# A change to a kernel

A Trainium2 kernel in raw Bass. Each change is traced through the code before it is run; then its result is given, and at the end why.

## The inputs

From the reference program:

~~~python
kernel_name = 'mk_prb_d1_jaxref_r8_3e673c'
~~~

The reference program's inputs, by name, type and shape:

~~~text
L0_attn_x: float32 [8, 512, 128]
L0_attn_ln_g: float32 [128]
L0_attn_ln_b: float32 [128]
L0_attn_combine_w: float32 [128, 256]
L0_attn_combine_b: float32 [128]
L0_attn_f_in_w: float32 [512, 128]
L0_attn_f_conv_w: float32 [256, 4]
L0_attn_f_conv_b: float32 [256]
L0_attn_f_x_w: float32 [40, 256]
L0_attn_f_dt_w: float32 [256, 8]
L0_attn_f_dt_b: float32 [256]
L0_attn_f_A_log: float32 [256, 16]
L0_attn_f_D: float32 [256]
L0_attn_f_out_w: float32 [128, 256]
L0_attn_b_in_w: float32 [512, 128]
L0_attn_b_conv_w: float32 [256, 4]
L0_attn_b_conv_b: float32 [256]
L0_attn_b_x_w: float32 [40, 256]
L0_attn_b_dt_w: float32 [256, 8]
L0_attn_b_dt_b: float32 [256]
L0_attn_b_A_log: float32 [256, 16]
L0_attn_b_D: float32 [256]
L0_attn_b_out_w: float32 [128, 256]
L0_ffn_router_w: float32 [8, 128]
L0_ffn_gate_w: float32 [8, 352, 128]
L0_ffn_up_w: float32 [8, 352, 128]
L0_ffn_down_w: float32 [8, 128, 352]
~~~

## The kernel

This version passes the check below. Parts that the changes do not touch are left out, as marked.

~~~python
import concourse.bass as bass
from concourse import mybir
from contextlib import ExitStack
F32 = mybir.dt.float32
I32 = mybir.dt.int32
U32 = mybir.dt.uint32
ALU = mybir.AluOpType
ACT = mybir.ActivationFunctionType
AX_X = mybir.AxisListType.X
P = 128
NB, L, H = 8, 512, 128
KB = L // P
NBLK = NB * KB
DI, DS, DR, NTAP = 256, 16, 8, 4
NDBC = DR + 2 * DS
G, DD = 4, 32
R = DS // G
J = DI // DD
RH = 2
NSTEP = J * R // RH
UNITS = 2 * NB
E, IF, IFP = 8, 352, 384
NCH = IFP // P
NTILE = NBLK + E - 1
EPS = 1e-5
LAST = UNITS * NSTEP
NP = 3
NA, NH = 4, 8
LEAD = 3
SUM_LAG = 2
LATE = 2
NW = 3
C_ON_DVE = (LAST - 5, LAST - 3, LAST - 1)
C_ID, C_TRI, C_SEL, C_IOTA, C_THR, C_NOTFIRST, C_TILE = 0, 128, 256, 288, 296, 328, 584
C_END = C_TILE + NTILE
NCOL = 14
def front_step(v, k):
    s0 = NSTEP * (v - 1)
    return s0 + k if s0 or k > 8 else max(0, (k + 8) // 2)
def fronts(m, k):
    return [v for v in range(1, UNITS) if front_step(v, k) == m]
def ln_step(c, part):
    return (0, 1, 3, 5)[part] if c == 1 else 1 + 6 * (c - 2) + (0, 4, 9, 12)[part]
def norms(m, part):
    return [c for c in range(1, NB) if ln_step(c, part) == m]
R0 = ln_step(NB - 1, 3) + 2
F0 = R0 + 24
G0 = F0 + 3 * NTILE + 11
def tiles_at(m, k):
    n, off = divmod(m - F0 - k, 3)
    return [n] if off == 0 and 0 <= n < NTILE else []
def gather_step(b):
    return G0 + 4 * b if b >= NB - LATE else max(G0 + 4 * b, NSTEP * (2 * b + 2) + 10)
def gathers(m, k):
    return [b for b in range(NB) if gather_step(b) + k == m]
def late_step(b):
    return NSTEP * (2 * b + 2) + (7 if b < NB - 1 else 1)
def out_step(b, k):
    s0 = NSTEP * (2 * b + 1)
    if b < NB - 1:
        return s0 + NSTEP + (5, 6, 7, 8, 5, 12)[k]
    return s0 + (13, 13, 14, NSTEP + 4, 13, NSTEP + 4)[k]
STEPS = max(LAST + SUM_LAG, late_step(NB - 1) + 1, out_step(NB - 1, 5) + 1, gather_step(NB - 1) + 9)
def place(s):
    return s // 4, (s // 2) % 2, s % 2
def c_on_pool(m):
    return m + 1 - sum(x <= m for x in C_ON_DVE)
def c_on_dve(m):
    return sum(x <= m for x in C_ON_DVE)
def mamba_moe_kernel(nc, x, in_wT, conv_wT, x_wT, dt_wT, A_log, out_w, comb_wT, comb_b,
                     col_vectors, router_wT, gate_up, down, consts, out):
    ctx = ExitStack()
    with ctx:
        def sb(name, shape, dt=F32):
            return ctx.enter_context(nc.sbuf_tensor(name, shape, dt))
        def sem(name):
            return ctx.enter_context(nc.semaphore(name))
        def sems(name, n):
            return [sem(f"{name}{i}") for i in range(n)]
        def dram(name, shape, dt=F32):
            return nc.dram_tensor(name, shape, dt, kind="Internal").ap()
        xn_d = dram("xn_scratch", (NBLK * P, H))
        xn2_d = dram("xn2_scratch", (NBLK * P, H))
        base_d = dram("base_scratch", (NBLK * P, H))
        attn_d = dram("attn_scratch", (NBLK * P, H))
        sorted_d = dram("sorted_tokens", (NTILE * P, H))
        ffn_d = dram("sorted_ffn", (NTILE * P, H))
        delta_d = dram("delta_scratch", (2, DD, J, L))
        du_d = dram("du_scratch", (2, DD, J, L))
        dbc_d = dram("dbc_scratch", (2, NDBC, L))
        def by_batch(t, b):
            return t.rearrange("(b k p) h -> b p k h", b=NB, p=P)[b]
        cst = sb("cst", [P, C_END])
        ones = sb("ones", [P, P])
        neg_half = sb("neg_half", [P, KB])
        w_in = sb("w_in", [P, 2, NTAP + 1, DI])
        w_x = sb("w_x", [P, 2, 2, NDBC])
        w_dt = sb("w_dt", [DR, 2, DI])
        diag_D = sb("diag_D", [P, 2, 2, P])
        w_out = sb("w_out", [P, 2, 2, H])
        cols = sb("cols", [P, 16])
        A_sb = sb("A_sb", [P, 2, J, R])
        rw = sb("rw", [P, E])
        comb_bias = sb("comb_bias", [1, H])
        xn = sb("xn", [P, KB, H])
        xn2 = sb("xn2", [P, KB, H])
        stats = sb("stats", [P, KB, 6])
        moments = sb("moments", [P, KB, 2])
        moments2 = sb("moments2", [P, KB, 2])
        rstd = sb("rstd", [P, KB])
        rstd2 = sb("rstd2", [P, KB])
        xnT = sb("xnT", [P, L])
        xn2_in = sb("xn2_in", [P, KB, H])
        xpad = sb("xpad", [P, 2, L + 6])
        xi = sb("xi", [P, 2, 2, L])
        tmpA = sb("tmpA", [P, 2, L])
        tmpB = sb("tmpB", [P, 2, L])
        du = tmpB
        zs = sb("zs", [P, 2, 2, L])
        dbc = sb("dbc", [NDBC, L])
        delta_rep = sb("delta_rep", [P, NP, 2, L])
        du_rep = sb("du_rep", [P, NP, 2, L])
        B_rep = sb("B_rep", [P, 2, R, L])
        C_rep = sb("C_rep", [P, 2, R, L])
        dA = sb("dA", [P, NA, RH * L + 1])
        hs = sb("hs", [P, NH, RH * L])
        yg = sb("yg", [P, 2, 2, L])
        base_in = sb("base_in", [P, KB, H])
        gu_w = sb("gu_w", [P, NW, 2, IFP])
# ... lines 130 to 134 left out
        ys = sb("ys", [P, 2, H])
        fin = (sb("fin", [P, KB, H]), xn)
        attn_in = sb("attn_in", [P, 2, KB, H])
        xin = attn_in
        logits = sb("logits", [P, NBLK, E])
        pos_u = sb("pos_u", [P, NBLK], U32)
        ej_i = sb("ej_i", [P, NTILE], I32)
        small = sb("small", [P, 64])
        def bank(name):
            return ctx.enter_context(nc.psum_tensor(name, [P, 512], F32))
        Y = [bank("y0"), bank("y1")]
        FB = [bank("front0"), bank("front1")]
        MB = bank("mixed")
        GB, UB, TB = bank("gate"), bank("up"), bank("turn")
# ... lines 149 to 157 left out
        def conv_bias(d, h):
            return cols[:, 2 * d + h:2 * d + h + 1]
        def dt_bias(d, h):
            return cols[:, 4 + 2 * d + h:5 + 2 * d + h]
        def scratch(i, n=NBLK * E):
            return gu_w[:, i // 3, :, :].rearrange("p a b -> p (a b)")[:, (i % 3) * 256:(i % 3) * 256 + n]
        in_front, in_rest = sem("in_front"), sem("in_rest")
        in_x = sems("in_x", 2)
# ... lines 166 to 188 left out
        dve_const, dve_win, dve_cbias, dve_diag, dve_wout = sem("dve_const"), sem("dve_win"), sem("dve_cbias"), sem("dve_diag"), sem("dve_wout")
        dve_norm, dve_xn, dve_xn2 = sem("dve_norm"), sem("dve_xn"), sem("dve_xn2")
        dve_xi, dve_zs, dve_delta, dve_du, dve_first = sem("dve_xi"), sem("dve_zs"), sem("dve_delta"), sem("dve_du"), sem("dve_first")
        dve_mult, dve_scan, dve_C, dve_gated = sem("dve_mult"), sem("dve_scan"), sem("dve_C"), sem("dve_gated")
        dve_sum, dve_route, dve_half, dve_acted = sem("dve_sum"), sem("dve_route"), sem("dve_half"), sem("dve_acted")
        dve_fin, dve_late = sem("dve_fin"), sem("dve_late")
        pool_zero, pool_rstd, pool_base = sem("pool_zero"), sem("pool_rstd"), sem("pool_base")
        pool_delta, pool_du, pool_C = sem("pool_delta"), sem("pool_du"), sem("pool_C")
        N_PREFIX = 6
        N_POS, N_TILE_EXPERT = 19, 22
        def wait_delta(e, v, h):
            if v == 0:
                e.wait_ge(dve_delta, h + 1)
            else:
                e.wait_ge(pool_delta, 2 * (v - 1) + h + 1)
        def wait_du(e, v, h):
            if v == 0:
                e.wait_ge(dve_du, h + 1)
            else:
                e.wait_ge(pool_du, 2 * (v - 1) + h + 1)
        def wait_c(e, m):
            e.wait_ge(pool_C, c_on_pool(m))
            if c_on_dve(m):
                e.wait_ge(dve_C, c_on_dve(m))
        def wait_pair(e, q):
            if q == 0:
                e.wait_ge(act_first, 2)
                e.wait_ge(dve_first, 2)
            else:
                e.wait_ge(in_pair[q % NP], 32 * ((q - 1) // NP + 1 if q % NP else q // NP))
        def sync_program(e):
            e.dma_start(xin[:, 0, :, :], by_batch(x, 0)).then_inc(in_x[0], 16)
            e.dma_start(cwb.rearrange("p d k c -> p (d k c)"),
                        conv_wT.unsqueeze(0).broadcast_to([P, 2 * NTAP * DI])).then_inc(in_front, 16)
            e.dma_start(inw_t, in_wT).then_inc(in_front, 16)
            e.dma_start(cols[:, 0:NCOL], col_vectors).then_inc(in_front, 16)
            e.dma_start(cst[:, :], consts).then_inc(in_front, 16)
            def store_norm(c):
                e.wait_ge(dve_xn, c + 1)
                e.dma_start(by_batch(xn_d, c), xn[:, :, :]).then_inc(out_xn, 16)
                e.wait_ge(pool_base, c + 1)
                e.dma_start(by_batch(base_d, c), xin[:, c % 2, :, :]).then_inc(out_base[c % 2], 16)
            def store_norm2(c):
                e.wait_ge(dve_xn2, c + 1)
                e.dma_start(by_batch(xn2_d, c), xn2[:, :, :]).then_inc(out_xn2, 16)
            def store_dbc(v):
                e.wait_ge(act_dbc, v + 1)
                if v >= 2:
                    e.wait_ge(in_bc[v % 2], 32 * (v // 2))
                e.dma_start(dbc_d[v % 2], dbc[:, :]).then_inc(out_dbc, 16)
            def load_bc(v):
                k = v % 2
                e.wait_ge(out_dbc, 16 * (v + 1))
                if v >= 2:
                    e.wait_ge(dve_mult, NSTEP // 2 * (v - 1))
                    wait_c(e, NSTEP * (v - 1) - 1)
                for dst, row in ((B_rep, DR), (C_rep, DR + DS)):
                    e.dma_start(dst[:, k, :, :].rearrange("p r t -> p (r t)"),
                                dbc_d[k, row:row + DS, :].rearrange("(g r) t -> g (r t)", g=G)
                                .unsqueeze(1).broadcast_to([G, DD, R * L])).then_inc(in_bc[k], 16)
            def store_delta(v):
                k = v % 2
                for h in range(2):
                    wait_delta(e, v, h)
                    if v >= 2 and h == 0:
                        q = 4 * (v - 2) + 3
                        wait_pair(e, q)
                    e.dma_start(delta_d[k].rearrange("e j t -> j e t")[4 * h:4 * h + 4],
                                tmpA[:, h, :]).then_inc(out_delta[h], 16)
                    wait_du(e, v, h)
                    e.dma_start(du_d[k].rearrange("e j t -> j e t")[4 * h:4 * h + 4],
                                du[:, h, :]).then_inc(out_delta[h], 16)
            def load_pair(v, p):
                k, q = v % 2, 4 * v + p
                e.wait_ge(out_delta[p // 2], 32 * (v + 1))
                if q >= NP:
                    e.wait_ge(dve_scan, 4 * (q - NP) + 4)
                if q == 1:
                    e.wait_ge(dve_win, 4)
                for dst, src in ((delta_rep, delta_d), (du_rep, du_d)):
                    e.dma_start(dst[:, q % NP, :, :].rearrange("p j t -> p (j t)"),
                                src[k, :, 2 * p:2 * p + 2, :].rearrange("e j t -> e (j t)")
                                .unsqueeze(0).broadcast_to([G, DD, 2 * L])).then_inc(in_pair[q % NP], 16)
            store_norm(0)
            store_norm2(0)
            store_dbc(0)
            load_bc(0)
            store_delta(0)
            load_pair(0, 1)
            e.wait_ge(pool_zero, 1)
            flat = sorted_d.rearrange("(n p) h -> p n h", p=P)
            for n in range(0, NTILE, KB):
                w = min(KB, NTILE - n)
                e.dma_start(flat[:, n:n + w, :],
                            act_f[:, :, :].rearrange("p a c -> p (a c)")[:, 0:w * H].rearrange(
                                "p (n h) -> p n h", h=H)).then_inc(out_clear, 16)
            for m in range(STEPS):
                u, s = divmod(m, NSTEP)
                for c in norms(m, 0):
                    if c >= 2:
                        e.wait_ge(out_base[c % 2], 16 * (c // 2))
                    e.dma_start(xin[:, c % 2, :, :], by_batch(x, c)).then_inc(in_x[c % 2], 16)
                for c in norms(m, 2):
                    store_norm(c)
                for c in norms(m, 3):
                    store_norm2(c)
                for v in fronts(m, 12):
                    load_pair(v, 1)
                if s == 0 and u < UNITS:
                    load_pair(u, 2)
                if s == 4 and u < UNITS:
                    load_pair(u, 3)
                for v in fronts(m, 2):
                    store_dbc(v)
                for v in fronts(m, 3):
                    load_bc(v)
                for v in fronts(m, 8):
                    store_delta(v)
                for v in fronts(m, 10):
                    load_pair(v, 0)
                if s == 5 and u % 2 == 0 and u + 2 < UNITS:
                    b = (u + 2) // 2
                    e.wait_ge(out_xn2, 16 * (b + 1))
                    if b >= 2:
                        e.wait_ge(pe_x_turned, b)
# ... lines 314 to 320 left out
                for b in range(NB):
                    if out_step(b, 5) == m:
                        e.wait_ge(dve_sum, b + 1)
                        dst = out if b >= NB - LATE else attn_d
                        e.dma_start(by_batch(dst, b), base_in[:, :, :]).then_inc(out_attn, 16)
                for c in range(NB):
                    if R0 + 2 + 2 * c == m:
# ... lines 328 to 332 left out
                for n in tiles_at(m, 0):
# ... lines 334 to 341 left out
                    if n >= NW:
                        e.wait_ge(pe_down, n - NW + 1)
                    for dst, src in ((gu_w[:, w, :, :].rearrange("p a c -> p (a c)"), gate_up),
                                     (dn_w[:, w, :, :].rearrange("p a c -> p (a c)"), down)):
                        ex = e.value_load(ej_i[0:1, n:n + 1], min_val=0, max_val=E - 1)
                        e.dma_start(dst, src[bass.ds(ex, 1)].rearrange("a p c -> p (a c)")).then_inc(in_expert[w], 16)
                for n in tiles_at(m, 9):
                    e.wait_ge(act_ys, n + 1)
# ... lines 350 to 354 left out
                for b in gathers(m, 0):
                    if b < NB - LATE:
                        e.wait_ge(out_attn, 16 * (b + 1))
                        if b >= 2:
                            e.wait_ge(out_fin[b % 2], 16 * (b // 2))
                        else:
                            e.wait_ge(out_sort[b % 2], 256)
                        e.dma_start(attn_in[:, b % 2, :, :], by_batch(attn_d, b)).then_inc(in_attn[b % 2], 16)
# ... lines 363 to 365 left out
        def tensor_program(e):
            def turn_xn(c):
                e.wait_ge(dve_xn, c + 1)
                if c == 0:
                    e.wait_ge(in_front, 64)
                elif c == 1:
                    e.wait_ge(dve_first, 2)
                else:
                    e.wait_ge(act_logits, c)
                for k in range(KB):
                    i = e.transpose(TB[:, k * P:(k + 1) * P], xn[:, k, :], ident)
                i.then_inc(pe_xn_turned, 1)
            def router(c):
                e.wait_ge(act_xnT, c + 1)
                if c == 0:
                    e.wait_ge(in_rest, 112)
                for k in range(KB):
                    i = e.matmul(TB[:, k * E:(k + 1) * E], xnT[:, k * P:(k + 1) * P], rw[:, :], start=True, stop=True)
                i.then_inc(pe_logits, 1)
            def turn_x(b):
                src = xn2_in if b else xn2
                if b:
                    e.wait_ge(in_xn2, 16 * b)
                    e.wait_ge(act_dt, 4 * b)
                else:
                    e.wait_ge(dve_xn2, 1)
                for k in range(KB):
                    i = e.transpose(FB[0][:, k * P:(k + 1) * P], src[:, k, :], ident)
                i.then_inc(pe_x_turned, 1)
            def in_proj(v, h, part):
                b, d = divmod(v, 2)
                if part == 0:
                    e.wait_ge(act_xpad, b + 1)
                    if v == 0:
                        e.wait_ge(dve_win, 4)
                    elif h == 0 or d == 1:
                        e.wait_ge(act_dt, 2 * (v - 1) + h + 1)
                for k in range(2 * part, 2 * part + 2):
                    at = k if d == 0 else 2 * (NTAP - 1) - k
                    i = e.matmul(FB[1 - h][:, :], w_in[:, d, k, h * P:(h + 1) * P], xpad[:, b % 2, at:at + L],
# ... lines 406 to 408 left out
            def z_proj(v, h):
                b, d = divmod(v, 2)
                e.wait_ge(act_th, 2 * v + h + 1)
                e.matmul(FB[1 - h][:, :], w_in[:, d, NTAP, h * P:(h + 1) * P], xpad[:, b % 2, 3:3 + L],
                         start=True, stop=True).then_inc(pe_z, 1)
# ... lines 414 to 428 left out
            def dt_proj(v):
                d = v % 2
                e.wait_ge(act_dbc, v + 1)
                for h in range(2):
                    e.wait_ge(dve_zs, 2 * v + h + 1)
                    e.matmul(FB[1 - h][:, :], w_dt[:, d, h * P:(h + 1) * P], dbc[0:DR, :],
                             start=True, stop=True).then_inc(pe_dt, 1)
# ... lines 436 to 450 left out
            def skip_mm(u, h):
                i = 2 * u + h
                if i == 0:
                    e.wait_ge(dve_diag, 4)
                if i >= 2:
                    e.wait_ge(dve_gated, i - 1)
                e.matmul(Y[h][:, :], diag_D[:, u % 2, h, :], xi[:, u % 2, h, :],
                         start=True, stop=False, skip_group_check=True).then_inc(pe_D, 1)
            def sum_states(u, s):
                p, rh, jj = place(s)
                m, h = NSTEP * u + s, p // 2
                wait_c(e, m)
                for r in range(RH):
                    for w in range(2):
                        c = (2 * p + w) % 4
                        i = e.matmul(Y[h][c * DD:(c + 1) * DD, :], sel, hs[:, (m - 1 + w) % NH, r * L:(r + 1) * L],
                                     start=False, stop=(rh == 1 and r == RH - 1), skip_group_check=True)
                i.then_inc(pe_y, 1)
            def bias_mm(b):
                if b < NB - 1:
                    e.wait_ge(act_dbc, min(2 * b + 4, UNITS))
                else:
                    e.wait_ge(dve_sum, NB - 1)
                if b == 0:
                    e.wait_ge(dve_const, 1)
                e.matmul(MB[:, :].rearrange("p (k h) -> p k h", k=KB), ones[0:1, :],
                         comb_bias[:, :].unsqueeze(1).broadcast_to([1, KB, H]),
                         start=True, stop=False, skip_group_check=True)
            def out_mm(b, q):
                e.wait_ge(dve_gated, 4 * b + q + 1)
                for k in range(KB):
                    i = e.matmul(MB[:, k * H:(k + 1) * H], yg[:, q // 2, q % 2, k * P:(k + 1) * P],
                                 w_out[:, q // 2, q % 2, :], start=False, stop=(q == 3), skip_group_check=True)
                i.then_inc(pe_out, 1)
# ... lines 485 to 501 left out
            for m in range(STEPS):
# ... lines 503 to 555 left out
                for n in tiles_at(m, 5):
# ... lines 557 to 563 left out
                    for a, dst, done in ((0, GB, pe_gate), (1, UB, pe_up)):
                        for c in range(NCH):
                            i = e.matmul(dst[:, c * P:(c + 1) * P], gu_w[:, w, a, c * P:(c + 1) * P], xsT[:, n % 2, :],
                                         start=True, stop=True)
                        i.then_inc(done, 1)
                if m >= SUM_LAG and (m - SUM_LAG) % 2 and m - SUM_LAG < LAST:
                    u2, s2 = divmod(m - SUM_LAG, NSTEP)
# ... lines 571 to 573 left out
        def scalar_program(e):
# ... lines 575 to 581 left out
            def turned_xn(c):
                e.wait_ge(pe_xn_turned, c + 1)
                e.copy(xnT[:, :], TB[:, :]).then_inc(act_xnT, 1)
            def keep_logits(c):
                e.wait_ge(pe_logits, c + 1)
                e.copy(logits[:, c * KB:(c + 1) * KB, :].rearrange("p k e -> p (k e)"),
                       TB[:, 0:KB * E]).then_inc(act_logits, 1)
            def turned_x(b):
                e.wait_ge(pe_x_turned, b + 1)
                if b == 0:
                    e.wait_ge(dve_const, 4)
                    e.wait_ge(in_front, 64)
                if b >= 2:
                    e.wait_ge(pe_z, 2 * (2 * b - 3) + 2)
                e.activation(xpad[:, b % 2, 3:3 + L], FB[0][:, :], ACT.Identity,
                             scale=cols[:, 12:13], bias=cols[:, 13:14]).then_inc(act_xpad, 1)
            def xi_act(v, h):
                e.wait_ge(pe_in, 2 * v + h + 1)
                if v == 0:
                    e.wait_ge(dve_cbias, 1)
                else:
                    e.wait_ge(out_delta[h], 32 * v)
                e.activation(tmpA[:, h, :], FB[1 - h][:, :], ACT.Identity, bias=conv_bias(v % 2, h))
                e.activation(tmpB[:, h, :], FB[1 - h][:, :], ACT.Tanh, bias=conv_bias(v % 2, h)).then_inc(act_th, 1)
            def z_act(v, h):
                e.wait_ge(pe_z, 2 * v + h + 1)
                e.wait_ge(dve_xi, 2 * v + h + 1)
                e.activation(tmpB[:, h, :], FB[1 - h][:, :], ACT.Tanh).then_inc(act_thz, 1)
            def dbc_out(v):
                e.wait_ge(pe_dbc, v + 1)
                if v >= 1:
                    e.wait_ge(out_dbc, 16 * v)
                    e.wait_ge(pe_dt, 2 * v)
                e.copy(dbc[:, :], MB[0:NDBC, :]).then_inc(act_dbc, 1)
            def softplus(v):
                for h in range(2):
                    e.wait_ge(pe_dt, 2 * v + h + 1)
                    e.wait_ge(dve_zs, 2 * v + h + 1)
                    e.activation(tmpA[:, h, :], FB[1 - h][:, :], ACT.Relu, bias=dt_bias(v % 2, h))
                    e.activation(tmpB[:, h, :], FB[1 - h][:, :], ACT.Abs, bias=dt_bias(v % 2, h)).then_inc(act_dt, 1)
                e.wait_ge(act_dt, 2 * v + 2)
                e.activation(tmpB[:, :, :], tmpB[:, :, :], ACT.Exp, scale=-1.0).then_inc(act_exp, 1)
                e.wait_ge(act_exp, v + 1)
                for h in range(2):
                    e.activation(tmpB[:, h, :], tmpB[:, h, :], ACT.Ln, bias=1.0).then_inc(act_log, 1)
            def decay(m):
# ... lines 628 to 635 left out
                if m >= NA:
                    e.wait_ge(dve_scan, m - NA + 1)
                src = delta_rep[:, q % NP, jj, 1:L] if d == 0 else delta_rep[:, q % NP, jj, 0:L - 1]
                for r in range(RH):
                    i = e.activation(dA[:, m % NA, r * L + 1:(r + 1) * L], src, ACT.Exp,
                                     scale=A_sb[:, d, 2 * p + jj, RH * rh + r:RH * rh + r + 1])
                i.then_inc(act_decay, 1)
# ... lines 643 to 660 left out
            for m in range(STEPS):
                if m + LEAD < LAST:
                    decay(m + LEAD)
                for c in norms(m, 2):
                    turned_xn(c)
                for c in norms(m, 3):
                    keep_logits(c)
                for v in fronts(m, -9):
# ... lines 669 to 679 left out
                for v in fronts(m, 5):
                    softplus(v)
                for n in tiles_at(m, 9):
                    e.wait_ge(pe_down, n + 1)
                    if n >= 2:
                        e.wait_ge(out_ys[n % 2], 16 * (n // 2))
                    e.copy(ys[:, n % 2, :], TB[:, 0:H]).then_inc(act_ys, 1)
                for n in tiles_at(m, 4):
                    e.wait_ge(pe_xs, n + 1)
                    if n >= 2:
                        e.wait_ge(pe_up, n - 1)
                    e.copy(xsT[:, n % 2, :], TB[:, 0:P]).then_inc(act_xsT, 1)
                for n in tiles_at(m, 5):
                    e.wait_ge(pe_gate, n + 1)
                    if n >= 2:
                        e.wait_ge(dve_acted, n - 1)
                    e.activation(th_f[:, n % 2, :], GB[:, 0:IFP], ACT.Tanh, scale=0.5).then_inc(act_thf, 1)
        def vector_program(e):
            def moments_of(src, mom, r, i):
                for k in range(KB):
                    o = e.bn_stats(stats[:, k, :], src[:, k, :])
                o.then_inc(dve_norm, 1)
                e.wait_ge(dve_norm, 3 * i + 1)
                for k in range(KB):
                    o = e.bn_aggr(mom[:, k, :], stats[:, k, :])
                o.then_inc(dve_norm, 1)
                e.wait_ge(dve_norm, 3 * i + 2)
                e.tensor_scalar(r[:, :], mom[:, :, 1], EPS, None, ALU.add).then_inc(dve_norm, 1)
            def normalize(dst, src, mom, r, done):
                for k in range(KB):
                    o = e.tensor_scalar(dst[:, k, :], src[:, k, :], mom[:, k, 0:1], r[:, k:k + 1],
                                        ALU.subtract, ALU.mult)
                o.then_inc(done, 1)
            def ln_first(c):
                e.wait_ge(in_x[c % 2], 16 * (c // 2 + 1))
                if c:
                    e.wait_ge(dve_xn, c)
                moments_of(xin[:, c % 2, :, :], moments, rstd, 2 * c)
            def ln_second(c):
                e.wait_ge(pool_rstd, 2 * c + 1)
                if c:
                    e.wait_ge(out_xn, 16 * c)
                    e.wait_ge(pe_xn_turned, c)
                    e.wait_ge(dve_xn2, c)
                    e.wait_ge(pool_base, c)
                normalize(xn, xin[:, c % 2, :, :], moments, rstd, dve_xn)
                e.wait_ge(dve_xn, c + 1)
                moments_of(xn, moments2, rstd2, 2 * c + 1)
            def ln_third(c):
                e.wait_ge(pool_rstd, 2 * c + 2)
                if c:
                    e.wait_ge(out_xn2, 16 * c)
                    e.wait_ge(pe_x_turned, 1)
                normalize(xn2, xn, moments2, rstd2, dve_xn2)
            def xi_mul(v, h):
                e.wait_ge(act_th, 2 * v + h + 1)
                if v >= 2:
                    e.wait_ge(pe_D, 2 * (v - 2) + 2)
                    wait_du(e, v - 2, 1)
                e.scalar_tensor_tensor(xi[:, v % 2, h, :], tmpB[:, h, :], 1.0, tmpA[:, h, :],
                                       ALU.add, ALU.mult).then_inc(dve_xi, 1)
            def z_mul(v, h):
                e.wait_ge(act_thz, 2 * v + h + 1)
                if v >= 2:
                    e.wait_ge(dve_gated, 2 * (v - 2) + h + 1)
                e.scalar_tensor_tensor(zs[:, v % 2, h, :], tmpB[:, h, :], 1.0, FB[1 - h][:, :],
                                       ALU.add, ALU.mult).then_inc(dve_zs, 1)
            def du_B(m):
                u, s = divmod(m, NSTEP)
                p, rh, jj = place(s)
                q = 4 * u + p
                if s % 4 == 0:
# ... lines 752 to 758 left out
                e.tensor_tensor(
                    hs[:, m % NH:m % NH + 2, :].rearrange("p j (r t) -> p j r t", r=RH),
                    du_rep[:, q % NP, :, :].unsqueeze(2).broadcast_to([P, 2, RH, L]),
                    B_rep[:, u % 2, RH * rh:RH * rh + RH, :].unsqueeze(1).broadcast_to([P, 2, RH, L]),
                    ALU.mult).then_inc(dve_mult, 1)
            def scan(m):
                d, n = (m // NSTEP) % 2, RH * L
                e.wait_ge(dve_mult, m // 2 + 1)
                e.wait_ge(act_decay, m + 1)
                a = dA[:, m % NA, 0:n] if d == 0 else dA[:, m % NA, 1:n + 1][:, ::-1]
                b = hs[:, m % NH, :] if d == 0 else hs[:, m % NH, :][:, ::-1]
                e.tensor_tensor_scan(b, a, b, 0.0, ALU.mult, ALU.add).then_inc(dve_scan, 1)
            def times_C(m):
                u, s = divmod(m, NSTEP)
                p, rh, jj = place(s)
                e.wait_ge(dve_scan, m + 1)
                e.tensor_tensor(hs[:, m % NH, :], hs[:, m % NH, :],
                                C_rep[:, u % 2, RH * rh:RH * rh + RH, :].rearrange("p r t -> p (r t)"),
                                ALU.mult).then_inc(dve_C, 1)
            def gate(u, h):
                e.wait_ge(pe_y, (NSTEP * u + 8 * h + 7) // 2 + 1)
                if u >= 2:
                    e.wait_ge(pe_out, 4 * (u // 2))
                e.tensor_tensor(yg[:, u % 2, h, :], Y[h][:, :], zs[:, u % 2, h, :], ALU.mult).then_inc(dve_gated, 1)
            def out_add(b):
                e.wait_ge(pe_out, 4 * b + 4)
                if b >= NB - LATE:
                    e.wait_ge(dve_late, b - (NB - LATE) + 1)
                else:
                    e.wait_ge(in_base, 16 * (b + 1))
                e.tensor_tensor(base_in[:, :, :].rearrange("p k h -> p (k h)"), MB[:, :],
                                base_in[:, :, :].rearrange("p k h -> p (k h)"), ALU.add).then_inc(dve_sum, 1)
            def route():
                one, val, pref, cnt, cum, tmp = (scratch(i) for i in range(6))
# ... lines 793 to 801 left out
                e.scalar_tensor_tensor(val.rearrange(ke, e=E), val.rearrange(ke, e=E), -float(E), iota,
                                       ALU.mult, ALU.add).then_inc(dve_route, 1)
                e.wait_ge(dve_route, 3)
                e.tensor_reduce(low, val.rearrange(ke, e=E), AX_X, ALU.min).then_inc(dve_route, 1)
# ... lines 806 to 812 left out
                e.tensor_tensor_scan(cum, cst[:, C_NOTFIRST:C_NOTFIRST + 256], cnt, 0.0,
                                     ALU.mult, ALU.add).then_inc(dve_route, 1)
                e.wait_ge(dve_route, 8)
                e.tensor_tensor(pref, pref, cum, ALU.add).then_inc(dve_route, 1)
                e.wait_ge(dve_route, 9)
                e.tensor_tensor(pref, pref, cnt, ALU.subtract).then_inc(dve_route, 1)
                e.wait_ge(dve_route, 10)
                total = cum.rearrange(ek, e=E)[:, :, NBLK - 1:NBLK].broadcast_to([P, E, NBLK])
# ... lines 821 to 823 left out
                ntile, end, first = small[:, 0:E], small[:, E:2 * E], small[:, 2 * E:3 * E]
                e.tensor_reduce(ntile, tmp.rearrange(ek, e=E), AX_X, ALU.add).then_inc(dve_route, 1)
                e.wait_ge(dve_route, 12)
                e.tensor_tensor_scan(end, ones[:, 0:E], ntile, 0.0, ALU.mult, ALU.add).then_inc(dve_route, 1)
                e.wait_ge(dve_route, 13)
                e.tensor_tensor(first, end, ntile, ALU.subtract).then_inc(dve_route, 1)
                e.wait_ge(dve_route, 14)
                e.scalar_tensor_tensor(
                    pref.rearrange(ek, e=E), first.unsqueeze(2).broadcast_to([P, E, NBLK]), float(P),
                    pref.rearrange(ek, e=E), ALU.mult, ALU.add).then_inc(dve_route, 1)
                e.wait_ge(dve_route, 15)
                e.tensor_tensor(pref, pref, one, ALU.mult).then_inc(dve_route, 1)
                e.wait_ge(dve_route, 16)
                e.tensor_reduce(low, pref.rearrange("p (e k) -> p k e", e=E), AX_X, ALU.add).then_inc(dve_route, 1)
                e.wait_ge(dve_route, 17)
                e.tensor_copy(pos_u[:, :], low).then_inc(dve_route, 2)
                te = scratch(6, NTILE * E)
                e.tensor_tensor(
                    te.rearrange("p (n e) -> p n e", e=E), end.unsqueeze(1).broadcast_to([P, NTILE, E]),
                    cst[:, C_TILE:C_TILE + NTILE].unsqueeze(2).broadcast_to([P, NTILE, E]),
                    ALU.is_le).then_inc(dve_route, 1)
                e.wait_ge(dve_route, 20)
                e.tensor_reduce(tmp[:, 0:NTILE], te.rearrange("p (n e) -> p n e", e=E), AX_X,
                                ALU.add).then_inc(dve_route, 1)
                e.wait_ge(dve_route, 21)
                e.tensor_scalar(ej_i[:, :], tmp[:, 0:NTILE], float(E - 1), None, ALU.min).then_inc(dve_route, 1)
            e.memset(ones[:, :], 1.0).then_inc(dve_const, 1)
            e.memset(neg_half[:, :], -0.5).then_inc(dve_const, 1)
            e.memset(xpad[:, :, 0:NTAP - 1], 0.0).then_inc(dve_const, 1)
            e.memset(xpad[:, :, L + NTAP - 1:], 0.0).then_inc(dve_const, 1)
            e.memset(dA[:, :, 0:RH * L + 1:L], 0.0).then_inc(dve_const, 1)
            ln_first(0)
            ln_second(0)
            e.wait_ge(in_front, 64)
            for d in range(2):
                e.scalar_tensor_tensor(
                    w_in[:, d, 0:NTAP, :], inw_t[:, d, 0:DI].unsqueeze(1).broadcast_to([P, NTAP, DI]), 0.5,
                    cwb[:, d, :, :], ALU.mult, ALU.mult).then_inc(dve_win, 1)
                e.tensor_scalar(w_in[:, d, NTAP, :], inw_t[:, d, DI:2 * DI], 0.5, None, ALU.mult).then_inc(dve_win, 1)
            e.tensor_scalar(cols[:, 0:4], cols[:, 0:4], 0.5, None, ALU.mult).then_inc(dve_cbias, 1)
            ln_third(0)
            for d in range(2):
                for h in range(2):
                    e.tensor_scalar(diag_D[:, d, h, :], ident, cols[:, 8 + 2 * d + h:9 + 2 * d + h], None,
                                    ALU.mult).then_inc(dve_diag, 1)
            e.wait_ge(pe_wout, 1)
            e.tensor_copy(w_out[:, :, :, :].rearrange("p d h o -> p (d h o)"), MB[:, :]).then_inc(dve_wout, 1)
            xi_mul(0, 0)
            xi_mul(0, 1)
            z_mul(0, 0)
            z_mul(0, 1)
            for h in range(2):
                e.wait_ge(act_log, h + 1)
                e.tensor_tensor(tmpA[:, h, :], tmpA[:, h, :], tmpB[:, h, :], ALU.add).then_inc(dve_delta, 1)
                e.wait_ge(dve_delta, h + 1)
                e.tensor_tensor(du[:, h, :], tmpA[:, h, :], xi[:, 0, h, :], ALU.mult).then_inc(dve_du, 1)
            for j in range(2):
                e.wait_ge(pe_first, 3 + j)
                e.tensor_copy(du_rep[:, 0, j, :], (TB, MB)[j][:, :]).then_inc(dve_first, 1)
            du_B(0)
            for m in range(STEPS):
                u, s = divmod(m, NSTEP)
                for c in norms(m, 1):
                    ln_first(c)
                for c in norms(m, 2):
                    ln_second(c)
                for c in norms(m, 3):
                    ln_third(c)
                if s == 12 and u < UNITS:
                    gate(u, 0)
# ... lines 894 to 903 left out
                for b in range(NB - LATE, NB):
                    if late_step(b) == m:
                        e.wait_ge(in_gather[b % 2], 64 * (b // 2 + 1))
                        e.wait_ge(in_base, 16 * (b + 1))
                        e.tensor_tensor(base_in[:, :, :], base_in[:, :, :], fin[b % 2][:, :, :],
                                        ALU.add).then_inc(dve_late, 1)
                for b in range(NB):
                    if out_step(b, 5) == m:
# ... lines 912 to 914 left out
                for n in tiles_at(m, 8):
# ... lines 916 to 920 left out
                    e.scalar_tensor_tensor(th_f[:, n % 2, :], th_f[:, n % 2, :], 1.0, GB[:, 0:IFP],
                                           ALU.add, ALU.mult).then_inc(dve_half, 1)
                    e.wait_ge(dve_half, n + 1)
                    e.wait_ge(pe_up, n + 1)
                    e.scalar_tensor_tensor(act_f[:, n % 2, :], th_f[:, n % 2, :], 0.5, UB[:, 0:IFP],
                                           ALU.mult, ALU.mult).then_inc(dve_acted, 1)
                for b in gathers(m, 8):
                    if b < NB - LATE:
                        e.wait_ge(in_attn[b % 2], 16 * (b // 2 + 1))
                        e.wait_ge(in_gather[b % 2], 64 * (b // 2 + 1))
                        e.tensor_tensor(fin[b % 2][:, :, :], fin[b % 2][:, :, :], attn_in[:, b % 2, :, :],
                                        ALU.add).then_inc(dve_fin, 1)
                if m + 1 < LAST and m % 2:
                    du_B(m + 1)
                if m < LAST:
                    scan(m)
                    if m in C_ON_DVE:
                        times_C(m)
        def gpsimd_program(e):
            def inverse_root(r, i):
                e.wait_ge(dve_norm, 3 * i + 3)
                if i == 0:
                    e.wait_ge(dve_const, 2)
                e.tensor_tensor(r[:, :], r[:, :], neg_half[:, :], ALU.pow).then_inc(pool_rstd, 1)
            def add_base(c):
                e.wait_ge(dve_xn, c + 1)
                e.tensor_tensor(xin[:, c % 2, :, :], xin[:, c % 2, :, :], xn[:, :, :], ALU.add).then_inc(pool_base, 1)
            e.memset(act_f[:, :, :], 0.0).then_inc(pool_zero, 1)
            inverse_root(rstd, 0)
            inverse_root(rstd2, 1)
            add_base(0)
            for m in range(STEPS):
                u, s = divmod(m, NSTEP)
                for c in norms(m, 1):
                    inverse_root(rstd, 2 * c)
                for c in norms(m, 2):
                    inverse_root(rstd2, 2 * c + 1)
                    add_base(c)
                for v in fronts(m, 8):
                    for h in range(2):
                        e.wait_ge(act_log, 2 * v + h + 1)
                        e.tensor_tensor(tmpA[:, h, :], tmpA[:, h, :], tmpB[:, h, :], ALU.add).then_inc(pool_delta, 1)
                        e.wait_ge(pool_delta, 2 * (v - 1) + h + 1)
                        e.wait_ge(dve_xi, 2 * v + h + 1)
                        e.tensor_tensor(du[:, h, :], tmpA[:, h, :], xi[:, v % 2, h, :], ALU.mult).then_inc(pool_du, 1)
                for c in range(NB):
                    for k in range(KB):
                        if R0 + 3 + 2 * c + k // 2 == m:
                            if k == 0:
                                e.wait_ge(in_sort[c % 2], 16 * (c // 2 + 1))
                            if c == 0 and k == 0:
                                e.wait_ge(dve_route, N_POS)
                                e.wait_ge(out_clear, 160)
                            e.indirect_dma_start(
                                out=sorted_d, out_offset=bass.IndirectOffsetOnAxis(
                                    ap=pos_u[:, c * KB + k:c * KB + k + 1], axis=0),
                                in_=attn_in[:, c % 2, k, :], in_offset=None).then_inc(out_sort[c % 2], 16)
                for b in gathers(m, 0):
                    if b == 0:
                        e.wait_ge(out_ys[0], 16 * (NTILE + 1) // 2)
                        e.wait_ge(out_ys[1], 16 * (NTILE // 2))
                    if b == 1:
                        e.wait_ge(out_xn, 16 * NB)
                        e.wait_ge(dve_xn2, NB)
                        e.wait_ge(pe_xn_turned, NB)
                    if b in (2, 3, 4, 5, 6, 7):
                        e.wait_ge(out_fin[b % 2], 16 * (b // 2))
                    for k in range(KB):
                        e.indirect_dma_start(
                            out=fin[b % 2][:, k, :], out_offset=None, in_=ffn_d,
                            in_offset=bass.IndirectOffsetOnAxis(
                                ap=pos_u[:, b * KB + k:b * KB + k + 1], axis=0)).then_inc(in_gather[b % 2], 16)
                if m < LAST and m not in C_ON_DVE:
# ... lines 994 to 997 left out
                    e.tensor_tensor(hs[:, m % NH, :], hs[:, m % NH, :],
                                    C_rep[:, u % 2, RH * rh:RH * rh + RH, :].rearrange("p r t -> p (r t)"),
                                    ALU.mult).then_inc(pool_C, 1)
        block = ctx.enter_context(nc.Block())
        block.sync(sync_program)
# ... lines 1003 to 1006 left out
def shape_constants():
    import numpy as np
    c = np.zeros((P, C_END), np.float32)
    c[:, C_ID:C_ID + P] = np.eye(P)
    c[:, C_TRI:C_TRI + P] = np.triu(np.ones((P, P)), 1)
    c[:, C_SEL:C_SEL + DD] = np.tile(np.eye(DD), (G, 1))
    c[:, C_IOTA:C_IOTA + E] = np.arange(E)
    c[:, C_THR:C_THR + NBLK] = P * np.arange(NBLK)
    c[:, C_NOTFIRST:C_NOTFIRST + E * NBLK] = np.tile(np.arange(NBLK) > 0, E)
    c[:, C_TILE:C_TILE + NTILE] = np.arange(NTILE)
    return c
def kernel(**inputs):
    import numpy as np
# ... lines 1020 to 1022 left out
    def both(name, lay):
        return np.ascontiguousarray(np.stack([lay(a[f"L0_attn_{d}_{name}"]) for d in "fb"]))
    def halves(v):
        return v.reshape(2, P).T
    gate_up = np.zeros((E, P, 2, IFP), np.float32)
    gate_up[:, :, 0, :IF] = a["L0_ffn_gate_w"].transpose(0, 2, 1)
# ... lines 1029 to 1052 left out
    for name, v in arrays.items():
        v = np.ascontiguousarray(v)
        fed["in_" + name] = v
        args.append(nc.dram_tensor("in_" + name, v.shape, mybir.dt.from_np(v.dtype), kind="ExternalInput").ap())
    out = nc.dram_tensor("out_0", (NBLK * P, H), F32, kind="ExternalOutput").ap()
    mamba_moe_kernel(nc, *args, out)
    r = run_bass_kernel_spmd(nc, [fed], core_ids=[0])
    return r.results[0]["out_0"].reshape(NB, L, H)
~~~

## The check

Each version is built for the chip and then run in the instruction-level simulator with its race detector on. The run must end, and the outputs must be finite and agree with the reference within bounds. A version can fail by a data race, a semaphore race, a deadlock, NaN or inf, wrong values, a read of memory that it has not written, or a refusal by the build. The simulator fills memory that was never written with NaN and refuses most reads of bytes that still belong to an earlier tile.

## Change 1, to the kernel above

~~~diff
--- before.py
+++ after.py
@@ -92,7 +92,7 @@
             return t.rearrange("(b k p) h -> b p k h", b=NB, p=P)[b]
         cst = sb("cst", [P, C_END])
         ones = sb("ones", [P, P])
-        neg_half = sb("neg_half", [P, KB])
+        neg_half = sb("neg_half", [P, 2 * KB])
         w_in = sb("w_in", [P, 2, NTAP + 1, DI])
         w_x = sb("w_x", [P, 2, 2, NDBC])
         w_dt = sb("w_dt", [DR, 2, DI])
@@ -106,9 +106,7 @@
         xn2 = sb("xn2", [P, KB, H])
         stats = sb("stats", [P, KB, 6])
         moments = sb("moments", [P, KB, 2])
-        moments2 = sb("moments2", [P, KB, 2])
-        rstd = sb("rstd", [P, KB])
-        rstd2 = sb("rstd2", [P, KB])
+        rstd = sb("rstd", [P, 2, KB])
         xnT = sb("xnT", [P, L])
         xn2_in = sb("xn2_in", [P, KB, H])
         xpad = sb("xpad", [P, 2, L + 6])
@@ -226,6 +224,7 @@
             def store_norm(c):
                 e.wait_ge(dve_xn, c + 1)
                 e.dma_start(by_batch(xn_d, c), xn[:, :, :]).then_inc(out_xn, 16)
+            def store_base(c):
                 e.wait_ge(pool_base, c + 1)
                 e.dma_start(by_batch(base_d, c), xin[:, c % 2, :, :]).then_inc(out_base[c % 2], 16)
             def store_norm2(c):
@@ -271,6 +270,7 @@
                                 .unsqueeze(0).broadcast_to([G, DD, 2 * L])).then_inc(in_pair[q % NP], 16)
             store_norm(0)
             store_norm2(0)
+            store_base(0)
             store_dbc(0)
             load_bc(0)
             store_delta(0)
@@ -292,6 +292,7 @@
                     store_norm(c)
                 for c in norms(m, 3):
                     store_norm2(c)
+                    store_base(c)
                 for v in fronts(m, 12):
                     load_pair(v, 1)
                 if s == 0 and u < UNITS:
@@ -695,42 +696,39 @@
                         e.wait_ge(dve_acted, n - 1)
                     e.activation(th_f[:, n % 2, :], GB[:, 0:IFP], ACT.Tanh, scale=0.5).then_inc(act_thf, 1)
         def vector_program(e):
-            def moments_of(src, mom, r, i):
-                for k in range(KB):
-                    o = e.bn_stats(stats[:, k, :], src[:, k, :])
-                o.then_inc(dve_norm, 1)
-                e.wait_ge(dve_norm, 3 * i + 1)
-                for k in range(KB):
-                    o = e.bn_aggr(mom[:, k, :], stats[:, k, :])
-                o.then_inc(dve_norm, 1)
-                e.wait_ge(dve_norm, 3 * i + 2)
-                e.tensor_scalar(r[:, :], mom[:, :, 1], EPS, None, ALU.add).then_inc(dve_norm, 1)
-            def normalize(dst, src, mom, r, done):
-                for k in range(KB):
-                    o = e.tensor_scalar(dst[:, k, :], src[:, k, :], mom[:, k, 0:1], r[:, k:k + 1],
-                                        ALU.subtract, ALU.mult)
-                o.then_inc(done, 1)
             def ln_first(c):
                 e.wait_ge(in_x[c % 2], 16 * (c // 2 + 1))
                 if c:
-                    e.wait_ge(dve_xn, c)
-                moments_of(xin[:, c % 2, :, :], moments, rstd, 2 * c)
+                    e.wait_ge(dve_xn2, c)
+                for k in range(KB):
+                    o = e.bn_stats(stats[:, k, :], xin[:, c % 2, k, :])
+                o.then_inc(dve_norm, 1)
+                e.wait_ge(dve_norm, 4 * c + 1)
+                for k in range(KB):
+                    o = e.bn_aggr(moments[:, k, :], stats[:, k, :])
+                o.then_inc(dve_norm, 1)
+                e.wait_ge(dve_norm, 4 * c + 2)
+                e.tensor_scalar(rstd[:, 0, :], moments[:, :, 1], EPS, None, ALU.add).then_inc(dve_norm, 1)
+                e.wait_ge(dve_norm, 4 * c + 3)
+                e.scalar_tensor_tensor(rstd[:, 1, :], rstd[:, 0, :], EPS, moments[:, :, 1],
+                                       ALU.mult, ALU.add).then_inc(dve_norm, 1)
+            def normalize(dst, c, i, done):
+                for k in range(KB):
+                    o = e.tensor_scalar(dst[:, k, :], xin[:, c % 2, k, :], moments[:, k, 0:1], rstd[:, i, k:k + 1],
+                                        ALU.subtract, ALU.mult)
+                o.then_inc(done, 1)
             def ln_second(c):
-                e.wait_ge(pool_rstd, 2 * c + 1)
+                e.wait_ge(pool_rstd, c + 1)
                 if c:
                     e.wait_ge(out_xn, 16 * c)
                     e.wait_ge(pe_xn_turned, c)
-                    e.wait_ge(dve_xn2, c)
                     e.wait_ge(pool_base, c)
-                normalize(xn, xin[:, c % 2, :, :], moments, rstd, dve_xn)
-                e.wait_ge(dve_xn, c + 1)
-                moments_of(xn, moments2, rstd2, 2 * c + 1)
+                normalize(xn, c, 0, dve_xn)
             def ln_third(c):
-                e.wait_ge(pool_rstd, 2 * c + 2)
                 if c:
                     e.wait_ge(out_xn2, 16 * c)
                     e.wait_ge(pe_x_turned, 1)
-                normalize(xn2, xn, moments2, rstd2, dve_xn2)
+                normalize(xn2, c, 1, dve_xn2)
             def xi_mul(v, h):
                 e.wait_ge(act_th, 2 * v + h + 1)
                 if v >= 2:
@@ -854,6 +852,7 @@
             e.memset(dA[:, :, 0:RH * L + 1:L], 0.0).then_inc(dve_const, 1)
             ln_first(0)
             ln_second(0)
+            ln_third(0)
             e.wait_ge(in_front, 64)
             for d in range(2):
                 e.scalar_tensor_tensor(
@@ -861,7 +860,6 @@
                     cwb[:, d, :, :], ALU.mult, ALU.mult).then_inc(dve_win, 1)
                 e.tensor_scalar(w_in[:, d, NTAP, :], inw_t[:, d, DI:2 * DI], 0.5, None, ALU.mult).then_inc(dve_win, 1)
             e.tensor_scalar(cols[:, 0:4], cols[:, 0:4], 0.5, None, ALU.mult).then_inc(dve_cbias, 1)
-            ln_third(0)
             for d in range(2):
                 for h in range(2):
                     e.tensor_scalar(diag_D[:, d, h, :], ident, cols[:, 8 + 2 * d + h:9 + 2 * d + h], None,
@@ -937,24 +935,24 @@
                     if m in C_ON_DVE:
                         times_C(m)
         def gpsimd_program(e):
-            def inverse_root(r, i):
-                e.wait_ge(dve_norm, 3 * i + 3)
-                if i == 0:
+            def inverse_root(c):
+                e.wait_ge(dve_norm, 4 * c + 4)
+                if c == 0:
                     e.wait_ge(dve_const, 2)
-                e.tensor_tensor(r[:, :], r[:, :], neg_half[:, :], ALU.pow).then_inc(pool_rstd, 1)
+                r = rstd[:, :, :].rearrange("p i k -> p (i k)")
+                e.tensor_tensor(r, r, neg_half[:, :], ALU.pow).then_inc(pool_rstd, 1)
             def add_base(c):
                 e.wait_ge(dve_xn, c + 1)
+                e.wait_ge(dve_xn2, c + 1)
                 e.tensor_tensor(xin[:, c % 2, :, :], xin[:, c % 2, :, :], xn[:, :, :], ALU.add).then_inc(pool_base, 1)
             e.memset(act_f[:, :, :], 0.0).then_inc(pool_zero, 1)
-            inverse_root(rstd, 0)
-            inverse_root(rstd2, 1)
+            inverse_root(0)
             add_base(0)
             for m in range(STEPS):
                 u, s = divmod(m, NSTEP)
                 for c in norms(m, 1):
-                    inverse_root(rstd, 2 * c)
-                for c in norms(m, 2):
-                    inverse_root(rstd2, 2 * c + 1)
+                    inverse_root(c)
+                for c in norms(m, 3):
                     add_base(c)
                 for v in fronts(m, 8):
                     for h in range(2):
~~~

### Trace

1. The diff, hunk by hunk.
- `neg_half` grows to [P, 8].
- `moments2` and `rstd2` go; `rstd` becomes [P, 2, 4].
- `store_base` is split from `store_norm` (`pool_base`, `out_base`, `xin`, `base_d`).
- `store_base(0)` is added after `store_norm2(0)`.
- `store_base(c)` is added at part 3 of the sync loop.
- VectorE: `dve_norm` counts 4 per batch, both scales come from one `moments`, and `normalize` always reads `xin`. The waits in `ln_first`, `ln_second` and `ln_third` change.
- `ln_third(0)` moves up, ahead of `wait_ge(in_front, 64)`.
- GpSimd: one `inverse_root(c)` on `pool_rstd`; `add_base` also waits on `dve_xn2` and moves to part 3.

2. Is the arithmetic the same? With variance v, the first norm has mean 0 and variance v/(v+EPS). The second norm gives (x−μ)/sqrt(v+EPS)/sqrt(v/(v+EPS)+EPS) = (x−μ)/sqrt(v + EPS·(v+EPS)). The new line computes `rstd[:, 0, :]`·EPS + `moments[:, :, 1]` = EPS·(v+EPS) + v. The two agree up to rounding.

3. Operands. `neg_half[:, :]` is set whole by the memset, and `inverse_root(0)` keeps `wait_ge(dve_const, 2)`. The flattened `rstd` is [P, 8] and matches `neg_half`. Both planes are written in `ln_first` before the power. The `scalar_tensor_tensor` has two SBUF inputs starting at partition 0, both [P, 4]. SBUF use changes by +16 −32 bytes for `neg_half` and `moments2`; the two `rstd` tiles merge at equal size.

4. `dve_norm` counts. Batch c raises the count to 4c+1, 4c+2, 4c+3, 4c+4: 1..4 for c=0, 13..16 for c=3, 29..32 for c=7. Each read of a preceding VectorE write has its wait, and `inverse_root` waits for 4c+4. `pool_rstd` rises once per batch, so `wait_ge(pool_rstd, c + 1)` names batch c's power.

5. Does `ln_third` read `rstd[:, 1]` before the power? Its own `pool_rstd` wait is gone. `ln_second(c)` stands earlier on the same queue and waits for c+1, and the single power covers both planes, so that wait closes it.

6. Overwrites in `ln_first(c)`. `moments` and `rstd` of batch c−1 are last read by `ln_third(c-1)`; `wait_ge(dve_xn2, c)` covers that. The reads by `ln_second(c-1)` lost their `dve_xn` wait here. The Trainium skill, "PSUM — Partial Sum Buffer", states that the VectorE queue is strict FIFO; these are earlier reads, and the later increment has been waited for. `stats` was last read by `bn_aggr` of c−1, and the wait for 4(c−1)+2 followed. The power of c−1 finished before `ln_second(c-1)` passed. In program order `ln_step(c,3)` precedes `ln_step(c+1,1)`? For c=1: 5 and 5, where part 1 comes before part 3 in the step. That needs a closer count.

7. Steps by hand. c=1: parts at 0, 1, 3, 5. c=2: 1+(0,4,9,12) = 1, 5, 10, 13. c=3: 7, 11, 16, 19. c=7: 31, 35, 40, 43. So `ln_first(2)` is at m=5 and `ln_third(1)` is at m=5. Likewise `ln_first(3)` is at m=11 and `ln_third(2)` is at m=13.

8. The VectorE loop at one m runs `for c in norms(m, 1): ln_first(c)`, then `norms(m, 2)`, then `for c in norms(m, 3): ln_third(c)`. At m=5, `norms(5, 1)` = [2] and `norms(5, 3)` = [1]. `ln_first(2)` is emitted first and runs `e.wait_ge(dve_xn2, c)` with c=2.

9. What is `dve_xn2` then? It is raised only by `normalize(xn2, c, 1, dve_xn2)` in `ln_third`. Before m=5 only `ln_third(0)` has run, so the value is 1. The increment to 2 belongs to `ln_third(1)`, which sits behind the wait on the same in-order queue. The wait can never be met. VectorE stops at m=5 on every schedule.

10. Does this agree with the passing code? There `ln_first(2)` waited on `dve_xn` ≥ 2, raised by `ln_second(1)` at m=3, before m=5. The `dve_xn2` ≥ c wait stood in `ln_second(c)`: m=10 for c=2, after m=5, and m=16 for c=3, after m=13. The schedule interleaved batches because `moments2` and `rstd2` were separate; `ln_step` is not in the diff.

11. Is anything met before m=5? Prologue on VectorE: `ln_first(0)`, `ln_second(0)`, `ln_third(0)` need `in_x[0]` ≥ 16 and `pool_rstd` ≥ 1, which GpSimd gives after `dve_norm` ≥ 4. `add_base(0)` waits for `dve_xn` and `dve_xn2` ≥ 1 before it overwrites `xin[:, 0]`, so both normalizations have read it. `store_base(0)` waits for `pool_base` ≥ 1, and `store_dbc(0)` follows without a cycle.
At m=1, `ln_first(1)` waits for `dve_xn2` ≥ 1, already met. `ln_second(1)` at m=3 waits for `pool_rstd` ≥ 2, `out_xn` ≥ 16, `pe_xn_turned` ≥ 1 and `pool_base` ≥ 1, all reachable. `xn` was also read by `add_base(0)`, covered by `pool_base`.

12. The sync queue. At m=1 the load of batch 2 into `xin[:, 0]` waits for `out_base[0]` ≥ 16, from `store_base(0)` issued earlier. That store followed `add_base(0)`, which followed `ln_third(0)`, so the overwrite is ordered. At m=5 `store_norm2(1)` waits for `dve_xn2` ≥ 2 and blocks behind step 9. For later batches, `store_base(1)` at m=5 precedes the load of batch 3 at m=7, but `store_base(2)` at m=13 and the load of batch 4 at 1+12 = 13 share a step, with the load first. It waits for `out_base[0]` ≥ 32, raised by `store_base(2)` later on the same queue: a second self-block, reached only after the first.

13. GpSimd at m=5: `inverse_root(2)` waits for `dve_norm` ≥ 12 ahead of `add_base(1)`; the count stays at 8, so this queue stops too. TensorE and ScalarE then stall on `dve_scan` and related counts. Parts of `decay`, `du_B`, `sync_program` and `gpsimd_program` are left out; the finding does not rest on them.

14. Weighing. The formula, shapes and the accesses up to m=4 are in order, with no race found before the stall. The wait `dve_xn2` ≥ 2 in `ln_first(2)` precedes its only increment on the same queue, which is certain on every schedule and comes first. The sync self-block at m=13 ranks second. The forecast is a deadlock at step m=5 of the VectorE program.

Verdict before the run: it deadlocks (chance of passing: 2 in 100).

### Result

The version deadlocked.

~~~text
DeadlockException: Deadlock detected!
simulate(): machine quiescent with 26 timeline(s) still parked — deadlock:
  core 0 I-104: parked on SemWait { wait: SyncWait { sync_type: semaphore, id: 176, ant_name: Some("dve_xn2"), wait_mode: sem_ge_imm, wait_value: Some(2), wait_reg: None }, receive_overhead_ns: 0 }
  core 0 I-2165: parked on SemWait { wait: SyncWait { sync_type: semaphore, id: 178, ant_name: Some("dve_zs"), wait_mode: sem_ge_imm, wait_value: Some(3), wait_reg: None }, receive_overhead_ns: 29 }
  core 0 I-4263: parked on SemWait { wait: SyncWait { sync_type: semaphore, id: 183, ant_name: Some("dve_scan"), wait_mode: sem_ge_imm, wait_value: Some(6), wait_reg: None }, receive_overhead_ns: 8 }
  core 0 I-6014: parked on SemWait { wait: SyncWait { sync_type: semaphore, id: 176, ant_name: Some("dve_xn2"), wait_mode: sem_ge_imm, wait_value: Some(2), wait_reg: None }, receive_overhead_ns: 7 }
[cut]
~~~

## Trying a fix

Step 9 found it: I-104 is `ln_first(2)` waiting for `dve_xn2` ≥ 2 ahead of `ln_third(1)`; the message is cut. Repair: batch-parity `moments` and `rstd`, waiting only for c−1, keeps the schedule. Step 12's self-block at m=13 needs loads after `store_base`.

~~~diff
--- before.py
+++ after.py
@@ -106,6 +106,6 @@
         xn2 = sb("xn2", [P, KB, H])
         stats = sb("stats", [P, KB, 6])
-        moments = sb("moments", [P, KB, 2])
-        rstd = sb("rstd", [P, 2, KB])
+        moments = sb("moments", [P, 2, KB, 2])
+        rstd = sb("rstd", [P, 2, 2, KB])
         xnT = sb("xnT", [P, L])
         xn2_in = sb("xn2_in", [P, KB, H])
@@ -285,8 +285,4 @@
             for m in range(STEPS):
                 u, s = divmod(m, NSTEP)
-                for c in norms(m, 0):
-                    if c >= 2:
-                        e.wait_ge(out_base[c % 2], 16 * (c // 2))
-                    e.dma_start(xin[:, c % 2, :, :], by_batch(x, c)).then_inc(in_x[c % 2], 16)
                 for c in norms(m, 2):
                     store_norm(c)
@@ -294,4 +290,8 @@
                     store_norm2(c)
                     store_base(c)
+                for c in norms(m, 0):
+                    if c >= 2:
+                        e.wait_ge(out_base[c % 2], 16 * (c // 2))
+                    e.dma_start(xin[:, c % 2, :, :], by_batch(x, c)).then_inc(in_x[c % 2], 16)
                 for v in fronts(m, 12):
                     load_pair(v, 1)
@@ -699,6 +699,6 @@
             def ln_first(c):
                 e.wait_ge(in_x[c % 2], 16 * (c // 2 + 1))
-                if c:
-                    e.wait_ge(dve_xn2, c)
+                if c >= 2:
+                    e.wait_ge(dve_xn2, c - 1)
                 for k in range(KB):
                     o = e.bn_stats(stats[:, k, :], xin[:, c % 2, k, :])
@@ -706,15 +706,15 @@
                 e.wait_ge(dve_norm, 4 * c + 1)
                 for k in range(KB):
-                    o = e.bn_aggr(moments[:, k, :], stats[:, k, :])
+                    o = e.bn_aggr(moments[:, c % 2, k, :], stats[:, k, :])
                 o.then_inc(dve_norm, 1)
                 e.wait_ge(dve_norm, 4 * c + 2)
-                e.tensor_scalar(rstd[:, 0, :], moments[:, :, 1], EPS, None, ALU.add).then_inc(dve_norm, 1)
+                e.tensor_scalar(rstd[:, c % 2, 0, :], moments[:, c % 2, :, 1], EPS, None, ALU.add).then_inc(dve_norm, 1)
                 e.wait_ge(dve_norm, 4 * c + 3)
-                e.scalar_tensor_tensor(rstd[:, 1, :], rstd[:, 0, :], EPS, moments[:, :, 1],
+                e.scalar_tensor_tensor(rstd[:, c % 2, 1, :], rstd[:, c % 2, 0, :], EPS, moments[:, c % 2, :, 1],
                                        ALU.mult, ALU.add).then_inc(dve_norm, 1)
             def normalize(dst, c, i, done):
                 for k in range(KB):
-                    o = e.tensor_scalar(dst[:, k, :], xin[:, c % 2, k, :], moments[:, k, 0:1], rstd[:, i, k:k + 1],
-                                        ALU.subtract, ALU.mult)
+                    o = e.tensor_scalar(dst[:, k, :], xin[:, c % 2, k, :], moments[:, c % 2, k, 0:1],
+                                        rstd[:, c % 2, i, k:k + 1], ALU.subtract, ALU.mult)
                 o.then_inc(done, 1)
             def ln_second(c):
@@ -940,5 +940,5 @@
                 if c == 0:
                     e.wait_ge(dve_const, 2)
-                r = rstd[:, :, :].rearrange("p i k -> p (i k)")
+                r = rstd[:, c % 2, :, :].rearrange("p i k -> p (i k)")
                 e.tensor_tensor(r, r, neg_half[:, :], ALU.pow).then_inc(pool_rstd, 1)
             def add_base(c):
~~~

`ln_first(3)` at m=11 waits for `dve_xn2` ≥ 2, raised at m=5, and batch 2 uses the planes batch 1 does not hold. At m=13 `store_base(2)` now precedes the load of batch 4, needed only at m=17. The tiles add 64 bytes per partition. The chief risk is a left-out wait on `out_base` that relied on the earlier store step; the printed order suggests none, so a pass is likely. Chance of passing: 85 in 100.

The patched version passed the check.

The pass confirms that the patched version ends with agreeing values; it was not run on a chip. The patch cures the fault. It gives up the single set of statistics tiles and the load's place ahead of `store_base`; the moved load was not tested alone. `ln_step` is another place to mend. "I-104 is `ln_first(2)`" is likely false: of the two waits on `dve_xn2`, I-104 is likely `store_norm2(1)` and I-6014 `ln_first(2)`.

## Why change 1 failed

The rule comes from the code: a wait cannot be met by an increment that stands behind it on the same queue. Before the change, `ln_first(c)` waited for `dve_xn` ≥ c and not for `dve_xn2`, and the separate `moments2` and `rstd2` let the next batch's first stage run ahead of `ln_third`.

A chip would hang too (not run): the Trainium skill, "Debugging Trainium Hangs", lists unsatisfiable semaphore waits as a cause of hangs.

The trace in hindsight. Steps 7 to 9 decided it, and they hold. The message fits steps 9 and 12.

Step 11's "all reachable" and step 13's stalls rested partly on left-out lines. The result settles the first: no earlier fault was reported, and the `dve_scan` wait for 6 fits a stop at m=5. The GpSimd stall on `dve_norm` is not in the printed part of the message. The sync self-block at m=13 recounts correctly but was never met in a run: the failing version stopped earlier, and the patched version no longer has that order. With the wait for c kept and `ln_step` unchanged, the VectorE block would also arise at m=11, where `ln_first(3)` comes before `ln_third(2)` at m=13.

To carry over. When a change moves a wait to an earlier stage of a hand-scheduled loop, or merges two buffers that let batches interleave, compute the step of the wait and of its increment for each batch. Where both are on one queue and in one step, check which the loop emits first.
